# A change to a kernel

A Trainium2 kernel in raw Bass. Each change is traced through the code before it is run; then its result is given, and at the end why.

## The inputs

The reference program's inputs, by name, type and shape:

~~~text
L0_attn_x: float32 [4, 1024, 512]
L0_attn_wq: float32 [512, 512]
L0_attn_bq: float32 [512]
L0_attn_wk: float32 [512, 512]
L0_attn_bk: float32 [512]
L0_attn_wv: float32 [512, 512]
L0_attn_bv: float32 [512]
L0_attn_wo: float32 [512, 512]
L0_attn_bo: float32 [512]
L0_ffn_gate_up_packed: int32 [2816, 64]
L0_ffn_gate_up_scales: float16 [4, 2816]
L0_ffn_down_packed: int32 [512, 176]
L0_ffn_down_scales: float16 [11, 512]
L0_c: float32 [4, 512]
L0_wmod: float32 [512, 3072]
~~~

## The kernel

This version passes the check below. Parts that the changes do not touch are left out, as marked.

~~~python
from contextlib import ExitStack
import concourse.bass as bass
from concourse import mybir
F32 = mybir.dt.float32
F32R = mybir.dt.float32r
F16 = mybir.dt.float16
I32 = mybir.dt.int32
ALU = mybir.AluOpType
ACT = mybir.ActivationFunctionType
P = 128
BATCH = 4
SEQ = 1024
D = 512
HEADS = 16
DK = D // HEADS
KC = D // P
TOK = 512
TT = TOK // P
JB = SEQ // TOK
INNER = 1408
FC = INNER // P
NIB = 8
WPG = P // NIB
XW = D + 2
# ... lines 25 to 31 stand in the diff
        return
    eng.wait_ge(sem, value)
class Steps:
    def __init__(self, eng, sem, per_round):
        self.eng, self.sem, self.per_round = eng, sem, per_round
    def start(self, rnd):
        self.base, self.n = rnd * self.per_round, 0
    def mark(self, ins):
        ins.then_inc(self.sem, 1)
        self.n += 1
        return self.base + self.n
    def link(self, ins):
        self.eng.wait_ge(self.sem, self.mark(ins))
    def end(self):
        assert self.n == self.per_round, self.n
def inverse_sqrt_guess(nc, steps, out, work, src, scale, eps):
    v, a, h = work
    steps.link(nc.vector.tensor_scalar(v, src, scale, eps, ALU.mult, ALU.add))
    nc.vector.tensor_scalar(h, v, -0.5, None, ALU.mult)
    steps.link(nc.vector.tensor_scalar(a.bitcast(I32), v.bitcast(I32), 1, None, ALU.arith_shift_right))
# ... lines 52 to 61 left out
def split_matmul(nc, out, parts, start_first, stop_last):
    for i, (stationary, moving) in enumerate(parts):
        last = nc.tensor.matmul(out, stationary, moving, start=start_first and i == 0,
                                stop=stop_last and i == len(parts) - 1)
    return last
def adaln_block(nc, x, wq_t, wk_t, wv_t, wo_t, bq, bk, bv, bo, gu_down_words, gu_scales, down_scales,
                c_t, wmod, consts, shifts, out):
    mod_cols_dram = nc.dram_tensor("mod_cols", (BATCH, P, 4 * KC), F32).ap()
    gate_rows_dram = nc.dram_tensor("gate_rows", (BATCH, 2, D), F32).ap()
# ... lines 71 to 73 left out
    with ExitStack() as ctx:
        const_sb = ctx.enter_context(nc.sbuf_tensor("const_sb", [P, C_END], F32))
        banks = [ctx.enter_context(nc.psum_tensor(f"bank{i}", [P, 512], F32)) for i in range(8)]
# ... lines 77 to 104 left out
                then = ff["tensor"](pe)
                att["tensor"](pe, then)
                then["blocks"]()
def attention(nc, ctx, memory, banks, const_sb, x_blocks, x2_dram, mod_cols_dram, gate_rows_dram,
# ... lines 109 to 115 stand in the diff
    def sem(name):
        return ctx.enter_context(nc.semaphore(name))
    weights = {n: (sb(f"{n}_hi", [P, KC, D], F32R), sb(f"{n}_lo", [P, KC, D], F32R)) for n in ("wq", "wk", "wv")}
    wq, wk, wv = weights["wq"], weights["wk"], weights["wv"]
    bq_sb = sb("bq_sb", [P, KC])
    bq_neg = sb("bq_neg", [P, KC])
    bk_rows = sb("bk_rows", [LO_ROW + 1, D], F32R)
    ones_rows = sb("ones_rows", [LO_ROW + 1, P], F32R)
# ... lines 124 to 127 left out
    h_full = [sb(f"h_full{i}", [P, TOK]) for i in range(2)]
    h_hi, h_lo = sb("h_hi", [P, KC, TOK], F32R), sb("h_lo", [P, KC, TOK], F32R)
# ... lines 130 to 132 left out
    q_exp = [sb(f"q_exp{i}", [P, TOK]) for i in range(2)]
    c_sb = sb("c_sb", [P, KC, BATCH])
    silu_c = sb("silu_c", [P, KC, BATCH])
    mod_cols = sb("mod_cols_sb", [P, BATCH, 4 * KC])
    bk_raw = sb("bk_raw", [1, D])
    stats = sb("stats", [P, TT, 6])
    moments = sb("moments", [P, 3, TT])
# ... lines 140 to 152 stand in the diff
        raw = [start_sb(f"{n}_raw", [P, KC, D]) for n in ("wk", "wv", "wq")]
        wmod_sb = start_sb("wmod_sb", [P, KC, 6 * D])
        mod_rows = [start_sb(f"mod_rows{i}", [BATCH, 2 * D]) for i in range(2)]
        gate_rows = raw[2][0:BATCH, 0:2, :].rearrange("b two d -> b (two d)")
        rows_sign = mod_rows[1]
    q_sb = [sb(f"q_sb{j}", [P, KC, TOK]) for j in range(JB)]
    m_hi, m_lo = sb("m_hi", [P, KC, D], F32R), sb("m_lo", [P, KC, D], F32R)
    qn_hi, qn_lo = sb("qn_hi", [P, KC, TOK], F32R), sb("qn_lo", [P, KC, TOK], F32R)
    m_full = [sb(f"m_full{i}", [P, D]) for i in range(2)]
    qn_full = [sb(f"qn_full{i}", [P, TOK]) for i in range(2)]
# ... lines 163 to 169 stand in the diff
    kv_psum = banks[4:6]
    den = banks[6]
    spread = banks[7]
    c_loaded, consts_loaded, bk_loaded, bq_loaded, late_loaded = (
        sem("c_loaded"), sem("consts_loaded"), sem("bk_loaded"), sem("bq_loaded"), sem("late_loaded"))
    raw_loaded = [sem(f"raw_loaded{i}") for i in range(3)]
    wmod_loaded = [sem(f"wmod_loaded{i}") for i in range(2)]
    silu_done, rows_done, rows_ready, cols_done, cols_ready, gates_ready, mod_saved = (
        sem("silu_done"), sem("rows_done"), sem("rows_ready"), sem("cols_done"), sem("cols_ready"),
        sem("gates_ready"), sem("mod_saved"))
    zeroed, small_ready, hi_ready, lo_ready, gate_steps = (
        sem("zeroed"), sem("small_ready"), sem("hi_ready"), sem("lo_ready"), sem("gate_steps"))
    x_loaded = [sem(f"x_loaded{j}") for j in range(JB)]
    mod_loaded = sem("mod_loaded")
    ga_loaded = sem("ga_loaded")
    x2_loaded = [sem(f"x2_loaded{j}") for j in range(JB)]
    x2_stored = [sem(f"x2_stored{j}") for j in range(JB)]
    norm_ready, xn_ready, turned, h_full_ready, h_ready = (
        sem("norm_ready"), sem("xn_ready"), sem("turned"), sem("h_full_ready"), sem("h_ready"))
    k_product, v_product, q_product, m_product, o_product = (
        sem("k_product"), sem("v_product"), sem("q_product"), sem("m_product"), sem("o_product"))
    k_exp_ready, k_ready, v_ready, q_exp_ready, q_ready = (
        sem("k_exp_ready"), sem("k_ready"), sem("v_ready"), sem("q_exp_ready"), sem("q_ready"))
    k_relu_ready, q_relu_ready = sem("k_relu_ready"), sem("q_relu_ready")
    kv_tile, heads_ready, kv_ready, kv_turned, kv_t_ready = (
        sem("kv_tile"), sem("heads_ready"), sem("kv_ready"), sem("kv_turned"), sem("kv_t_ready"))
    m_read, m_ready = sem("m_read"), sem("m_ready")
# ... lines 197 to 203 stand in the diff
    NT = JB * TT
    NC = JB * KC
    def rounds(eng, emit):
        emit(0, None, True)
        with eng.Fori(1, BATCH - 1) as b:
            emit(b, b - 1, True)
        emit(BATCH - 1, BATCH - 2, False)
        emit(None, BATCH - 1, False)
# ... lines 212 to 217 left out
    def sync(sp, then):
# ... lines 219 to 231 left out
        def load_leaving(e, last=False):
# ... lines 233 to 249 left out
        sp.dma_start(raw[1][:], wv_t.rearrange("(k p) n -> p k n", p=P)).then_inc(raw_loaded[1], 16)
# ... lines 251 to 253 left out
        for b in range(BATCH):
            sp.dma_start(mod_cols_dram[b], mod_cols[:, b, :]).then_inc(mod_saved, 16)
        sp.wait_ge(gates_ready, 1)
        sp.dma_start(gate_rows_dram.rearrange("b two d -> b (two d)"), gate_rows).then_inc(mod_saved, 16)
        sp.wait_ge(mod_saved, 16 * (BATCH + 1))
        with sp.Fori(1, BATCH) as b:
            load_batch(b)
            load_leaving(b - 1)
        load_leaving(BATCH - 1, last=True)
        for j in range(JB):
            store(sp, BATCH - 1, j)
    def gpsimd(pool, then):
        for j in range(JB):
            nc.gpsimd.memset(credit[:, j:j + 1], 0.0).then_inc(x2_stored[j], 16)
# ... lines 268 to 274 stand in the diff
        def emit(b, e, more):
            if e is None:
                return
            pool.wait_ge(ga_loaded, 16 * (e + 1))
            pool.wait_ge(x2_biased, JB * e + 1)
            nc.gpsimd.tensor_tensor(ga_bo[:], ga_all[:], bo_all[:], ALU.mult).then_inc(ga_bo_ready, 1)
            pool.wait_ge(ga_bo_ready, e + 2)
            for j in range(JB):
                pool.wait_ge(x2_loaded[j], 16 * (e + 1))
                for t in range(TT):
                    last = nc.gpsimd.tensor_tensor(x2[j][:, t, 0:D], x2[j][:, t, 0:D], ga_bo[:], ALU.add)
                last.then_inc(x2_biased, 1)
        rounds(pool, emit)
    def scalar(act, then):
        def normalize(b, j):
            act.wait_ge(norm_ready, b * JB + j + 1)
            for t in range(TT):
                nc.scalar.activation(x_in[j][:, t, :], x_in[j][:, t, :], ACT.Identity,
                                     bias=shift[:, t:t + 1], scale=rstd[:, t:t + 1]).then_inc(xn_ready, 1)
# ... lines 294 to 305 left out
        def take_kv(b, j, t):
# ... lines 307 to 309 left out
            nc.scalar.activation(k_exp[t % 2][:], prod[0][:], ACT.Relu, scale=-1.0).then_inc(k_relu_ready, 1)
# ... lines 311 to 315 left out
            nc.scalar.activation(v_sb[t % 2][:, :, 0:P], prod[1][:].rearrange("p (g n) -> p g n", g=KC),
                                 ACT.Copy).then_inc(v_ready, 1)
        def take_q(b, j, k):
# ... lines 319 to 321 left out
            nc.scalar.activation(q_exp[k % 2][:], prod[k % 2][:], ACT.Relu, scale=-1.0,
                                 bias=bq_neg[:, k:k + 1]).then_inc(q_relu_ready, 1)
            act.wait_ge(q_relu_ready, n + 1)
            nc.scalar.activation(q_exp[k % 2][:], q_exp[k % 2][:], ACT.Exp, scale=-1.0
                                 ).then_inc(q_exp_ready, 1)
        def split_weights(i, name):
            act.wait_ge(raw_loaded[i], 16)
            nc.scalar.activation(weights[name][0][:], raw[i][:], ACT.Copy).then_inc(hi_ready, 1)
        act.dma_start(const_sb[:], consts).then_inc(consts_loaded, 16)
        act.dma_start(bk_raw[:], bk).then_inc(bk_loaded, 16)
        act.dma_start(bq_sb[:], bq).then_inc(bq_loaded, 16)
        act.dma_start(raw[0][:], wk_t.rearrange("(k p) n -> p k n", p=P)).then_inc(raw_loaded[0], 16)
        act.dma_start(raw[2][:], wq_t.rearrange("(k p) n -> p k n", p=P)).then_inc(raw_loaded[2], 16)
# ... lines 335 to 337 left out
        act.wait_ge(c_loaded, 16)
        nc.scalar.activation(silu_c[:], c_sb[:], ACT.Silu).then_inc(silu_done, 1)
        act.wait_ge(bk_loaded, 16)
# ... lines 341 to 347 stand in the diff
                                 ACT.Identity, bias=const_sb[r:r + 1, C_MASK + r:C_MASK + r + 1],
                                 scale=0.0).then_inc(small_ready, 1)
        act.wait_ge(bq_loaded, 16)
        nc.scalar.activation(bq_neg[:], bq_sb[:], ACT.Copy, scale=-1.0
                             ).then_inc(small_ready, 1)
        split_weights(0, "wk")
        normalize(0, 0)
        split_weights(1, "wv")
        for c in range(KC):
            modulate(0, 0, c)
        split_weights(2, "wq")
        act.wait_ge(small_ready, 5)
        act.wait_ge(ones_set, 2)
        def emit(b, e, more):
            for j in range(JB):
                next_in = b is not None and (j + 1 < JB or more)
                if b is not None:
                    for t in range(TT):
# ... lines 366 to 378 left out
        rounds(act, emit)
    def vector(dve, then):
        norms = Steps(dve, norm_steps, 16)
# ... lines 382 to 388 stand in the diff
            nc.vector.tensor_tensor(apart, stats[:, :, 1], stats[:, :, 4], ALU.subtract)
            steps.link(nc.vector.tensor_tensor(spread_sq, stats[:, :, 2], stats[:, :, 5], ALU.add))
            steps.link(nc.vector.tensor_tensor(apart, apart, apart, ALU.mult))
            steps.link(nc.vector.scalar_tensor_tensor(spread_sq, apart, D / 4, spread_sq, ALU.mult, ALU.add))
            inverse_sqrt(nc, steps, rstd_out, work, spread_sq, 1.0 / D, LN_EPS)
            return nc.vector.scalar_tensor_tensor(shift_out, both, -0.5, rstd_out, ALU.mult, ALU.mult)
# ... lines 395 to 405 left out
        def split_h(b, j, c):
# ... lines 407 to 410 left out
            nc.vector.tensor_tensor(h_lo[:, c, :], h_full[c % 2][:], h_hi[:, c, :].bitcast(F32),
                                    ALU.subtract).then_inc(h_ready, 1)
        def finish_kv(b):
            dve.wait_ge(kv_tile, NT * (b + 1))
            kvs.start(b)
            for i in range(2):
                last = nc.vector.tensor_copy(
                    k_sum[:, 2 * i:2 * i + 2], kv_psum[i][:, 0:2 * VW].rearrange("p (g n) -> p g n", g=2)[:, :, P])
            kvs.link(last)
            for k in range(KC):
                nc.vector.tensor_scalar(k_sum_heads[:, k, :], head_mask[:, k, :], k_sum[:, k:k + 1], None,
                                        ALU.mult).then_inc(heads_ready, 1)
            marks = []
            for k in range(KC):
                at = (k % 2) * VW
                marks.append(kvs.mark(nc.vector.scalar_tensor_tensor(
                    kv_sb[:, k, :], bv_all[:, k * P:(k + 1) * P], k_sum[:, k:k + 1],
                    kv_psum[k // 2][:, at:at + P], ALU.mult, ALU.add)))
            for k in range(KC):
                dve.wait_ge(kv_steps, marks[k])
                nc.vector.tensor_tensor(kv_sb[:, k, :], kv_sb[:, k, :], mask, ALU.mult).then_inc(kv_ready, 1)
            kvs.end()
        def take_k(b, j, t):
# ... lines 434 to 436 left out
            nc.vector.scalar_tensor_tensor(k_sb[t % 2][:], prod[0][:], 0.0, k_exp[t % 2][:],
                                           ALU.max, ALU.add).then_inc(k_ready, 1)
        def take_q(b, j, k):
            n = b * NC + j * KC + k
            dve.wait_ge(q_relu_ready, n + 1)
            qs.link(nc.vector.tensor_scalar(q_sb[j][:, k, :], prod[k % 2][:],
                                            bq_sb[:, k:k + 1], 0.0, ALU.add, ALU.max))
            dve.wait_ge(q_exp_ready, n + 1)
            nc.vector.tensor_tensor(q_sb[j][:, k, :], q_exp[k % 2][:], q_sb[j][:, k, :],
                                    ALU.add).then_inc(q_ready, 1)
# ... lines 447 to 458 stand in the diff
            dve.wait_ge(m_product, KC * e + k + 1)
            if k >= 2:
                dve.wait_ge(m_ready, KC * e + k - 1)
            nc.vector.tensor_tensor(m_full[k % 2][:], spread[:], ga_all[:], ALU.mult).then_inc(m_read, 1)
            dve.wait_ge(m_read, KC * e + k + 1)
            outs.link(nc.vector.tensor_copy(m_hi[:, k, :], m_full[k % 2][:]))
            nc.vector.tensor_tensor(m_lo[:, k, :], m_full[k % 2][:], m_hi[:, k, :].bitcast(F32),
                                    ALU.subtract).then_inc(m_ready, 1)
        def scale_q(e, j, k):
            n = e * NC + j * KC + k
            dve.wait_ge(spread_ready, n + 1)
            if k >= 2:
                dve.wait_ge(qn_ready, n - 1)
            nc.vector.tensor_tensor(qn_full[k % 2][:], q_sb[j][:, k, :], spread[:], ALU.mult).then_inc(spread_read, 1)
            dve.wait_ge(spread_read, n + 1)
            outs.link(nc.vector.tensor_copy(qn_hi[:, k, :], qn_full[k % 2][:]))
            nc.vector.tensor_tensor(qn_lo[:, k, :], qn_full[k % 2][:], qn_hi[:, k, :].bitcast(F32),
                                    ALU.subtract).then_inc(qn_ready, 1)
        def take_o(e, j, t):
            n = e * NT + j * TT + t
            if t == 0:
                dve.wait_ge(x2_biased, e * JB + j + 2)
            dve.wait_ge(o_product, n + 1)
            nc.vector.tensor_tensor(x2[j][:, t, 0:D], prod[t % 2][:], x2[j][:, t, 0:D],
                                    ALU.add).then_inc(o_read, 1)
            dve.wait_ge(o_read, n + 3)
            return outs.mark(nc.vector.bn_stats(stats[:, t, :], x2[j][:, t, 0:D]))
        gates = Steps(dve, gate_steps, 3)
        def take_rows(i):
            dve.wait_ge(rows_done, 2 * (i + 1))
            wait(dve, cols_done, i - 1)
            nc.vector.tensor_copy(mod_rows[i % 2][:, 0:D], den[0:BATCH, :]).then_inc(rows_ready, 1)
            nc.vector.tensor_scalar(mod_rows[i % 2][:, D:2 * D], spread[0:BATCH, :], 1.0 if i < 2 else 0.0, None,
                                    ALU.add).then_inc(rows_ready, 1)
        def take_cols(i):
            dve.wait_ge(cols_done, i + 1)
            src = prod[1][:, 0:2 * KC * BATCH].rearrange("p (c b) -> p b c", b=BATCH)
            nc.vector.tensor_copy(mod_cols[:, :, 2 * KC * i:2 * KC * (i + 1)], src).then_inc(cols_ready, 1)
            nc.vector.tensor_copy(mod_now[:, 2 * KC * i:2 * KC * (i + 1)], src[:, 0, :]).then_inc(cols_ready, 1)
        def make_gates():
            gates.start(0)
            g = mod_rows[0][:]
            dve.wait_ge(rows_ready, 6)
            dve.wait_ge(lo_ready, 3)
            gates.link(nc.vector.scalar_tensor_tensor(gate_rows, g, -1.0, g, ALU.mult, ALU.max))
            gates.link(nc.vector.tensor_scalar(gate_rows, gate_rows, 0.25, None, ALU.max))
            gates.link(nc.vector.tensor_scalar(rows_sign[:], g, 0.0, 2.0, ALU.is_ge, ALU.mult))
            nc.vector.scalar_tensor_tensor(gate_rows, rows_sign[:], -1.0, gate_rows, ALU.add,
                                           ALU.mult).then_inc(gates_ready, 1)
        def split_weights(i, name):
            dve.wait_ge(hi_ready, i + 1)
            nc.vector.tensor_tensor(weights[name][1][:], raw[i][:], weights[name][0][:].bitcast(F32),
                                    ALU.subtract).then_inc(lo_ready, 1)
        nc.vector.memset(ones_rows[:].bitcast(F32), 0.0)
# ... lines 513 to 516 left out
        dve.wait_ge(small_ready, 1)
        nc.vector.tensor_tensor(bk_rows[LO_ROW:LO_ROW + 1, :], bk_raw[:],
                                bk_rows[0:1, :].bitcast(F32), ALU.subtract)
# ... lines 520 to 527 left out
        def emit(b, e, more):
# ... lines 529 to 534 left out
            for j in range(JB):
# ... lines 536 to 561 left out
                for t in range(TT):
                    if next_in:
                        split_h(*following(b, j), t)
                    if e is not None:
                        last = take_o(e, j, t)
# ... lines 567 to 574 left out
                if e is not None:
                    dve.wait_ge(out_steps, last)
                    normalization(outs, x2[j][:, :, D], x2[j][:, :, D + 1]).then_inc(x2_ready, 1)
            if b is not None:
                qs.end()
            if e is not None:
                outs.end()
        rounds(dve, emit)
# ... lines 583 to 590 stand in the diff
            pe.wait_ge(k_ready, n + 1)
            pe.wait_ge(v_ready, n + 1)
            for g in range(KC):
                at = (g % 2) * VW
                last = nc.tensor.matmul(kv_psum[g // 2][:, at:at + VW], k_sb[t % 2][:, g * P:(g + 1) * P],
                                        v_sb[t % 2][:, g, :], start=(j == 0 and t == 0 and g % 2 == 0),
                                        stop=(j == JB - 1 and t == TT - 1), skip_group_check=True)
            last.then_inc(kv_tile, 1)
        def turn_x(b, j, c):
# ... lines 600 to 602 left out
            for t in range(TT):
                last = nc.tensor.transpose(turn[c % 2][:, t * P:(t + 1) * P],
                                           x_in[j][:, t, c * P:(c + 1) * P], ident)
            last.then_inc(turned, 1)
        def times_wo(e, k):
            if k == 0:
                pe.wait_ge(kv_t_ready, e + 1)
            else:
                pe.wait_ge(m_read, KC * e + k)
            nc.tensor.matmul(spread[:], kv_t[:, k * P:(k + 1) * P], wo_sb[:, k, :],
                             start=True, stop=True).then_inc(m_product, 1)
        def project_kv(b, e, j, t):
# ... lines 615 to 623 left out
            if first:
                pe.wait_ge(lo_ready, 1)
# ... lines 626 to 637 left out
            if first:
                pe.wait_ge(cols_ready, 2)
                pe.wait_ge(lo_ready, 2)
# ... lines 641 to 645 left out
        def project_q(b, j, k):
            n = b * NC + j * KC + k
            s = slice(k * P, (k + 1) * P)
# ... lines 649 to 655 left out
            for c in range(KC):
                parts += [(wq[0][:, c, s], h_hi[:, c, :]), (wq[1][:, c, s], h_hi[:, c, :]),
                          (wq[0][:, c, s], h_lo[:, c, :])]
            split_matmul(nc, prod[k % 2][:], parts, True, True).then_inc(q_product, 1)
# ... lines 660 to 671 stand in the diff
            if t == 0:
                pe.wait_ge(qn_ready, e * NC + (j + 1) * KC)
                pe.wait_ge(m_ready, KC * (e + 1))
            if t >= 2 or b is None:
# ... lines 676 to 679 left out
            for k in range(KC):
                parts += [(qn_hi[:, k, s], m_hi[:, k, :]), (qn_hi[:, k, s], m_lo[:, k, :]),
                          (qn_lo[:, k, s], m_hi[:, k, :])]
            split_matmul(nc, prod[t % 2][:], parts, True, True).then_inc(o_product, 1)
        def mod_rows_product(i):
# ... lines 685 to 687 left out
            for into, section in zip((den, spread), PAIRS[i]):
                for k in range(KC):
                    last = nc.tensor.matmul(into[0:BATCH, :], silu_c[:, k, :],
                                            wmod_sb[:, k, section * D:(section + 1) * D],
                                            start=(k == 0), stop=(k == KC - 1))
                last.then_inc(rows_done, 1)
        def turn_mod(i):
            pe.wait_ge(rows_ready, 2 * (i + 1))
            for c in range(2 * KC):
                last = nc.tensor.transpose(prod[1][:, c * BATCH:(c + 1) * BATCH],
                                           mod_rows[i % 2][:, c * P:(c + 1) * P], ident[0:BATCH, 0:BATCH])
            last.then_inc(cols_done, 1)
        pe.wait_ge(silu_done, 1)
        mod_rows_product(0)
        pe.wait_ge(consts_loaded, 16)
        turn_mod(0)
        for c in range(KC):
            turn_x(0, 0, c)
        pe.wait_ge(small_ready, 4)
        def emit(b, e, more):
            if e is not None:
                pe.wait_ge(kv_ready, KC * (e + 1))
                if b is not None:
                    pe.wait_ge(h_full_ready, b * NC + KC)
                for k in range(KC):
                    last = nc.tensor.transpose(turn[0][:, k * P:(k + 1) * P], kv_sb[:, k, :], ident)
                last.then_inc(kv_turned, 1)
            for j in range(JB):
# ... lines 716 to 728 left out
                for k in range(KC):
                    if e is not None:
                        spread_recip(e, j, k)
                    if b is not None:
                        if e is None and j == 0 and k == 0:
                            pe.wait_ge(lo_ready, 3)
# ... lines 735 to 755 left out
def mlp(nc, ctx, att, banks, const_sb, words, gu_scales, down_scales, shifts, x2_dram, mod_cols_dram,
        gate_rows_dram, out_blocks):
    ident = const_sb[:, C_ID:C_ID + P]
    GU = KC * 2 * P
# ... lines 760 to 762 left out
    def sb(name, shape, dt=F32):
        return ctx.enter_context(nc.sbuf_tensor(name, shape, dt))
    def sem(name):
        return ctx.enter_context(nc.semaphore(name))
    scale16 = sb("scale16", [P, 2 * FC * KC], F16)
    scale = sb("scale", [P, 2, FC, KC])
    down_scale = [sb(f"down_scale{i}", [P, D], F16) for i in range(2)]
    shift_sb = sb("shift_sb", [P, 1], I32)
    raw = [sb(f"raw{i}", [P, GU + D], I32) for i in range(2)]
# ... lines 772 to 795 left out
    words_loaded = [sem(f"words_loaded{i}") for i in range(2)]
    scales_loaded, scale_ready, masked = sem("scales_loaded"), sem("scale_ready"), sem("masked")
    gu_ready, down_full_ready, down_hi_ready, down_ready = (
        sem("gu_ready"), sem("down_full_ready"), sem("down_hi_ready"), sem("down_ready"))
    x_loaded, mod_loaded, res_loaded, gb_loaded, out_stored = (
        sem("x2_in_loaded"), sem("mod_b_loaded"), sem("res_loaded"), sem("gb_loaded"), sem("out_stored"))
    xn_ready, turned, h_full_ready, h_hi_ready, h_ready = (
        sem("xn2_ready"), sem("turned2"), sem("h2_full_ready"), sem("h2_hi_ready"), sem("h2_ready"))
    part_done, acc_first, acc_step, silu_ready, prod_ready, hid_hi_ready, hid_ready, hid_used = (
        sem("part_done"), sem("acc_first"), sem("acc_step"), sem("silu_ready"), sem("prod_ready"),
        sem("hid_hi_ready"), sem("hid_ready"), sem("hid_used"))
    squares_ready, y_read, y_scaled, y_gated, o_ready = (
        sem("squares_ready"), sem("y_read"), sem("y_scaled"), sem("y_gated"), sem("o_ready"))
    prep_steps, rms_steps = sem("prep_steps"), sem("rms_steps")
    last_gated, last_ready, last_stored = sem("last_gated"), sem("last_ready"), sem("last_stored")
# ... lines 811 to 826 left out
    def sync(sp):
# ... lines 828 to 839 left out
        def load_words(f):
            wait(sp, gu_ready, f - 1)
            wait(sp, down_full_ready, f - 1)
            for s in range(NIB):
                sp.dma_start(raw[f % 2][s * WPG:(s + 1) * WPG, :], words[f]).then_inc(words_loaded[f % 2], 16)
            sp.dma_start(down_scale[f % 2][:], down_scales[f:f + 1, :].squeeze(0).partition_broadcast(P)
                         ).then_inc(words_loaded[f % 2], 16)
        def start():
            sp.wait_ge(att["q_ready"], BATCH * JB * KC)
            sp.wait_ge(att["kv_tile"], BATCH * JB * TT)
# ... lines 850 to 864 left out
        def blocks():
            for f in range(3, FC):
                load_words(f)
            for j in range(JB):
                sp.wait_ge(att["x2_stored"][j], 16 * (BATCH + 1))
# ... lines 870 to 879 left out
    def gpsimd(pool):
        def expand(f):
# ... lines 882 to 884 left out
            nc.gpsimd.tensor_tensor(down_full[:], half[:, GU:GU + D], down_scale[f % 2][:],
                                    ALU.mult).then_inc(down_full_ready, 1)
            pool.wait_ge(down_hi_ready, f + 1)
            nc.gpsimd.tensor_tensor(down_w[:, f, 1, :], down_full[:], down_w[:, f, 0, :].bitcast(F32),
                                    ALU.subtract).then_inc(down_ready, 1)
        def finish_out(n, t):
# ... lines 891 to 894 left out
            nc.gpsimd.tensor_tensor(o_sb[:, t, :], o_sb[:, t, :], gb_all[:], ALU.mult).then_inc(y_gated, 1)
            pool.wait_ge(y_gated, n * TT + t + 1)
            nc.gpsimd.tensor_tensor(o_sb[:, t, :], o_sb[:, t, :], x_res[:, t, 0:D],
                                    ALU.add).then_inc(o_ready, 1)
# ... lines 899 to 902 left out
        def emit(n, par, last):
# ... lines 904 to 907 left out
            for f in range(FC):
# ... lines 909 to 913 left out
                nc.gpsimd.tensor_tensor(hid_lo[s][:], gate[s][:], hid_hi[s][:].bitcast(F32),
                                        ALU.subtract).then_inc(hid_ready, 1)
# ... lines 916 to 920 left out
    def scalar(act):
        def expand(f):
            act.wait_ge(masked, f + 1)
            half = raw[f % 2][:].bitcast(F16).rearrange("p (n two) -> p n two", two=2)[:, :, 1]
            nc.scalar.activation(gu_w[:, f, :, :, :].rearrange("p g u n -> p (g u n)"), half[:, 0:GU],
                                 ACT.Copy, scale=FP4_SCALE).then_inc(gu_ready, 1)
            act.wait_ge(down_full_ready, f + 1)
            nc.scalar.activation(down_w[:, f, 0, :], down_full[:], ACT.Copy).then_inc(down_hi_ready, 1)
# ... lines 929 to 935 left out
        def modulate(n, c, i):
# ... lines 937 to 939 left out
            nc.scalar.activation(h_full[c % 2][:], part[i][:], ACT.Identity,
                                 bias=mod_now[:, 2 * KC + c:2 * KC + c + 1],
                                 scale=mod_now[:, 3 * KC + c:3 * KC + c + 1]).then_inc(h_full_ready, 1)
# ... lines 943 to 951 left out
        def scale_y(n, t):
            act.wait_ge(rms_steps, 12 * (n + 1))
            wait(act, out_stored, 16 * n)
            nc.scalar.activation(o_sb[:, t, :], y_sb[:, t, :], ACT.Copy,
                                 scale=rms[:, t:t + 1]).then_inc(y_scaled, 1)
# ... lines 957 to 960 left out
        def hidden_hi(q, s):
            act.wait_ge(prod_ready, q + 1)
            wait(act, hid_used, (q - 1) * TT)
            nc.scalar.activation(hid_hi[s][:], gate[s][:], ACT.Copy).then_inc(hid_hi_ready, 1)
        def start():
            act.wait_ge(att["kv_tile"], BATCH * JB * TT)
# ... lines 967 to 971 left out
        def emit(n, par, last):
            first = isinstance(n, int) and n == 0
            for f in range(FC):
# ... lines 975 to 980 left out
                for u in range(2):
                    act.wait_ge(part_done, 8 * q + u + 1)
                    wait(act, prod_ready, q - 1)
                    if first and f == 0:
                        act.wait_ge(scale_ready, 1)
                        act.wait_ge(att["o_read"], BATCH * JB * TT + 2)
                    nc.scalar.activation(acc[s][u][:], part[u][:], ACT.Identity,
                                         scale=scale[:, u, f, 0:1]).then_inc(acc_first, 1)
# ... lines 989 to 1019 left out
    def vector(dve):
        prep = Steps(dve, prep_steps, 2 * FC)
        outs = Steps(dve, rms_steps, 12)
# ... lines 1023 to 1029 left out
        def split(n, c, par):
# ... lines 1031 to 1033 left out
            nc.vector.tensor_tensor(h_lo[par][:, c, :], h_full[c % 2][:], h_hi[par][:, c, :].bitcast(F32),
                                    ALU.subtract).then_inc(h_ready, 1)
# ... lines 1036 to 1045 left out
        def take_scales():
            dve.wait_ge(scales_loaded, 32)
            nc.vector.tensor_copy(scale[:].rearrange("p u f g -> p (u f g)"), scale16[:]).then_inc(scale_ready, 1)
        def product(q, s):
            dve.wait_ge(silu_ready, q + 1)
            dve.wait_ge(acc_step, 6 * q + 6)
            nc.vector.tensor_tensor(gate[s][:], gate[s][:], acc[s][1][:], ALU.mult).then_inc(prod_ready, 1)
        def emit(n, par, last):
            first = isinstance(n, int) and n == 0
            for f in range(FC):
# ... lines 1056 to 1059 left out
                for g in range(1, KC):
                    for u in range(2):
# ... lines 1062 to 1066 left out
                        nc.vector.scalar_tensor_tensor(acc[s][u][:], part[(2 * g + u) % 4][:],
                                                       scale[:, u, f, g:g + 1], acc[s][u][:],
                                                       ALU.mult, ALU.add).then_inc(acc_step, 1)
# ... lines 1070 to 1077 left out
        def finish():
# ... lines 1079 to 1084 left out
            for t in range(TT):
                dve.wait_ge(y_read, (NB - 1) * TT + t + 1)
                nc.vector.scalar_tensor_tensor(o_last[:, t, :], y_sb[:, t, :], rms[:, t:t + 1], gb_all[:],
                                               ALU.mult, ALU.mult).then_inc(last_gated, 1)
                dve.wait_ge(last_gated, t + 1)
                nc.vector.tensor_tensor(o_last[:, t, :], o_last[:, t, :], x_res[:, t, 0:D],
                                        ALU.add).then_inc(last_ready, 1)
        return dict(unpack=unpack, take_scales=take_scales, split=split,
                               blocks=lambda: pairs(dve, emit, finish))
    def tensor(pe):
# ... lines 1095 to 1098 left out
        def transposes(n, c, i):
# ... lines 1100 to 1102 left out
            for t in range(TT):
                last = nc.tensor.transpose(part[i][:, t * P:(t + 1) * P],
                                           xn[:, t, c].rearrange("p s a -> p (s a)"), ident)
            last.then_inc(turned, 1)
# ... lines 1107 to 1123 left out
        def start():
            pe.wait_ge(att["h_full_ready"], BATCH * JB * KC)
            for c in range(KC):
                transposes(0, c, c)
        def emit(n, par, last):
# ... lines 1129 to 1133 left out
            for f in range(FC):
# ... lines 1135 to 1137 left out
                for i in range(KC):
                    gate_up(q, f, par, i)
                    if f >= LAG:
                        if f == LAG:
                            if first:
                                pe.wait_ge(att["o_read"], BATCH * JB * TT + 2)
# ... lines 1144 to 1149 left out
                    if i == 0 and not last and TURN_AT <= f < TURN_AT + KC:
# ... lines 1151 to 1157 left out
def kernel(**inputs):
    import numpy as np
    import concourse.bacc as bacc
    from concourse.bass_utils import run_bass_kernel_spmd
    a = {name: np.asarray(value) for name, value in inputs.items()}
    order = np.arange(P).reshape(WPG, NIB).T.reshape(-1)
    consts = np.zeros((P, C_END), np.float32)
    consts[:, C_ID:C_ID + P] = np.eye(P)
# ... lines 1166 to 1175 stand in the diff
        wmod[:, section] = wmod[:, section][:, :, order]
    gu = a["L0_ffn_gate_up_packed"].reshape(2, FC, P, KC, WPG)[:, :, order]
    gu = gu.transpose(1, 4, 3, 0, 2).reshape(FC, WPG, KC * 2 * P)
    down = a["L0_ffn_down_packed"].reshape(D, FC, WPG).transpose(1, 2, 0)
    gu_scales = a["L0_ffn_gate_up_scales"].reshape(KC, 2, FC, P)[:, :, :, order].transpose(3, 1, 2, 0)
    arrays = {
        "x": a["L0_attn_x"].reshape(BATCH * SEQ, D),
        "wq_t": a["L0_attn_wq"].T, "wk_t": a["L0_attn_wk"].T, "wv_t": a["L0_attn_wv"].T, "wo_t": a["L0_attn_wo"].T,
        "bq": a["L0_attn_bq"].reshape(KC, P).T, "bk": a["L0_attn_bk"].reshape(1, D),
        "bv": a["L0_attn_bv"], "bo": a["L0_attn_bo"],
        "gu_down_words": np.concatenate([gu, down], axis=2),
        "gu_scales": gu_scales.reshape(P, 2 * FC * KC),
        "down_scales": a["L0_ffn_down_scales"],
        "c_t": a["L0_c"].T.reshape(KC, P, BATCH).transpose(1, 0, 2),
        "wmod": wmod.reshape(D, 6 * D),
        "consts": consts, "shifts": shifts,
# ... lines 1192 to 1201 left out
~~~

## The check

Each version is built for the chip and then run in the instruction-level simulator with its race detector on. The run must end, and the outputs must be finite and agree with the reference within bounds. A version can fail by a data race, a semaphore race, a deadlock, NaN or inf, wrong values, a read of memory that it has not written, or a refusal by the build. The simulator fills memory that was never written with NaN and refuses most reads of bytes that still belong to an earlier tile.

## Change 1, to the kernel above

~~~diff
--- before.py
+++ after.py
@@ -25,7 +25,10 @@
 LN_EPS = 1e-5
 RMS_EPS = 1e-6
 DEN_EPS = 1e-8
-C_ID, C_MASK, C_HEAD, C_SEL, C_END = 0, P, 2 * P, 2 * P + KC * HEADS, 2 * P + KC * HEADS + D
+QUAD = P // 4
+C_ID, C_MASK, C_HEAD, C_SEL = 0, P, 2 * P, 2 * P + KC * QUAD
+C_PART = C_SEL + D
+C_END = C_PART + 2
 LO_ROW = 32
 def wait(eng, sem, value):
     if isinstance(value, int) and value <= 0:
@@ -109,7 +112,7 @@
               wq_t, wk_t, wv_t, wo_t, bq, bk, bv, bo, c_t, wmod, consts):
     ident = const_sb[:, C_ID:C_ID + P]
     mask = const_sb[:, C_MASK:C_MASK + P]
-    head_mask = const_sb[:, C_HEAD:C_SEL].rearrange("p (k h) -> p k h", h=HEADS)
+    head_mask = const_sb[:, C_HEAD:C_SEL].rearrange("p (k h) -> p k h", h=QUAD)
     VW = P + 1
     def sb(name, shape, dt=F32):
         return memory.enter_context(nc.sbuf_tensor(name, shape, dt))
@@ -140,13 +143,14 @@
     work = [sb(f"rsqrt_work{i}", [P, TT])[:] for i in range(3)]
     credit = sb("credit", [P, 5])
     k_sum = sb("k_sum", [P, KC])
-    k_sum_heads = sb("k_sum_heads", [P, KC, HEADS])
+    k_sum_heads = sb("k_sum_heads", [P, KC, QUAD])
     kv_sb = sb("kv_sb", [P, KC, P])
-    recip_rows = sb("recip_rows", [LO_ROW + HEADS, TOK], F32R)
+    recip_hi = sb("recip_hi", [P, P], F32R)
+    recip_rows = sb("recip_rows", [P, P], F32R)
     wo_sb = sb("wo_sb", [P, KC, D])
     bv_all = sb("bv_all", [P, D])
     bo_all = sb("bo_all", [P, D])
-    head_rows = sb("head_rows", [LO_ROW + HEADS, D], F32R)
+    head_rows = sb("head_rows", [P, D], F32R)
     with ExitStack() as start_memory:
         def start_sb(name, shape):
             return start_memory.enter_context(nc.sbuf_tensor(name, shape, F32))
@@ -163,7 +167,7 @@
     ga_all = sb("ga_all", [P, D])
     ga_bo = sb("ga_bo", [P, D])
     kv_t = sb("kv_t", [P, D])
-    recip = sb("recip", [HEADS, TOK])
+    recip = sb("recip", [P, P])
     x2 = [sb(f"x2_{j}", [P, TT, XW]) for j in range(JB)]
     turn = banks[0:2]
     prod = banks[2:4]
@@ -197,7 +201,7 @@
     den_product, recip_ready, spread_ready, spread_read, qn_ready = (
         sem("den_product"), sem("recip_ready"), sem("spread_ready"), sem("spread_read"), sem("qn_ready"))
     ga_bo_ready, x2_biased, o_read, x2_ready = sem("ga_bo_ready"), sem("x2_biased"), sem("o_read"), sem("x2_ready")
-    ones_set, zero_set = sem("ones_set"), sem("zero_set")
+    ones_set = sem("ones_set")
     norm_steps, kv_steps, q_steps, split_steps, out_steps = (
         sem("norm_steps"), sem("kv_steps"), sem("q_steps"), sem("split_steps"), sem("out_steps"))
     PAIRS = ((0, 1), (3, 4), (2, 5))
@@ -268,7 +272,6 @@
         nc.gpsimd.memset(credit[:, 2:3], 0.0).then_inc(ga_bo_ready, 1)
         nc.gpsimd.memset(credit[:, 3:4], 0.0).then_inc(x2_biased, 1)
         nc.gpsimd.memset(credit[:, 4:5], 0.0).then_inc(o_read, 2)
-        nc.gpsimd.memset(recip_rows[:].bitcast(F32), 0.0).then_inc(zero_set, 1)
         for i in range(2):
             nc.gpsimd.memset(v_sb[i][:, :, P:VW], 1.0).then_inc(ones_set, 1)
         pool.wait_ge(late_loaded, 48)
@@ -341,7 +344,7 @@
         act.wait_ge(zeroed, 1)
         nc.scalar.activation(bk_rows[0:1, :], bk_raw[:], ACT.Copy).then_inc(small_ready, 1)
         act.wait_ge(consts_loaded, 16)
-        nc.scalar.activation(head_rows[:], const_sb[0:LO_ROW + HEADS, C_SEL:C_END], ACT.Copy
+        nc.scalar.activation(head_rows[:], const_sb[:, C_SEL:C_SEL + D], ACT.Copy
                              ).then_inc(small_ready, 1)
         for r in (0, LO_ROW):
             nc.scalar.activation(ones_rows[r:r + 1, :], const_sb[r:r + 1, C_ID:C_ID + P],
@@ -382,7 +385,7 @@
         kvs = Steps(dve, kv_steps, 1 + KC)
         qs = Steps(dve, q_steps, JB * KC)
         splits = Steps(dve, split_steps, KC)
-        outs = Steps(dve, out_steps, KC + JB * (2 + KC + TT + 15))
+        outs = Steps(dve, out_steps, KC + JB * (4 + KC + TT + 15))
         def normalization(steps, rstd_out, shift_out):
             both, apart, spread_sq = moments[:, 0, :], moments[:, 1, :], moments[:, 2, :]
             nc.vector.tensor_tensor(both, stats[:, :, 1], stats[:, :, 4], ALU.add)
@@ -447,12 +450,12 @@
         def reciprocal(e, j):
             n = e * JB + j
             dve.wait_ge(den_product, n + 1)
-            outs.link(nc.vector.tensor_scalar(recip[:], den[0:HEADS, :], DEN_EPS, None, ALU.add))
+            outs.link(nc.vector.tensor_scalar(recip[:], den[:, 0:P], DEN_EPS, None, ALU.add))
             outs.link(nc.vector.reciprocal(recip[:], recip[:]))
-            nc.vector.tensor_copy(recip_rows[0:HEADS, :], recip[:]).then_inc(recip_ready, 1)
-            dve.wait_ge(recip_ready, 2 * n + 1)
-            nc.vector.tensor_tensor(recip_rows[LO_ROW:LO_ROW + HEADS, :], recip[:],
-                                    recip_rows[0:HEADS, :].bitcast(F32), ALU.subtract).then_inc(recip_ready, 1)
+            outs.link(nc.vector.tensor_copy(recip_hi[:], recip[:]))
+            outs.link(nc.vector.tensor_scalar(recip[:], recip[:], const_sb[:, C_PART + 1:C_PART + 2], None, ALU.mult))
+            nc.vector.scalar_tensor_tensor(recip_rows[:], recip_hi[:].bitcast(F32), const_sb[:, C_PART:C_PART + 1],
+                                           recip[:], ALU.mult, ALU.add).then_inc(recip_ready, 1)
         def split_m(e, k):
             if k == 0:
                 dve.wait_ge(ga_loaded, 16 * (e + 1))
@@ -583,8 +586,9 @@
     def tensor(pe, then):
         def denominators(e, j):
             for k in range(KC):
-                last = nc.tensor.matmul(den[0:HEADS, :], k_sum_heads[:, k, :], q_sb[j][:, k, :],
-                                        start=(k == 0), stop=(k == KC - 1))
+                for t in range(TT):
+                    last = nc.tensor.matmul(den[t * QUAD:(t + 1) * QUAD, 0:P], k_sum_heads[:, k, :],
+                                            q_sb[j][:, k, t * P:(t + 1) * P], start=(k == 0), stop=(k == KC - 1))
             last.then_inc(den_product, 1)
         def key_value(b, j, t):
             n = b * NT + j * TT + t
@@ -660,12 +664,15 @@
         def spread_recip(e, j, k):
             n = e * NC + j * KC + k
             if k == 0:
-                pe.wait_ge(recip_ready, 2 * (e * JB + j + 1))
+                pe.wait_ge(recip_ready, e * JB + j + 1)
                 pe.wait_ge(m_read, KC * (e + 1))
             else:
                 pe.wait_ge(spread_read, n)
-            nc.tensor.matmul(spread[:], head_rows[:, k * P:(k + 1) * P], recip_rows[:],
-                             start=True, stop=True).then_inc(spread_ready, 1)
+            for t in range(TT):
+                q = slice(t * QUAD, (t + 1) * QUAD)
+                last = nc.tensor.matmul(spread[:, t * P:(t + 1) * P], head_rows[q, k * P:(k + 1) * P],
+                                        recip_rows[q, :], start=True, stop=True)
+            last.then_inc(spread_ready, 1)
         def times_m(b, e, j, t):
             n = e * NT + j * TT + t
             s = slice(t * P, (t + 1) * P)
@@ -1166,10 +1173,11 @@
     head = np.arange(P) // DK
     consts[:, C_MASK:C_MASK + P] = head[:, None] == head[None, :]
     for k in range(KC):
-        one = (k * (P // DK) + head)[:, None] == np.arange(HEADS)[None, :]
-        consts[:, C_HEAD + k * HEADS:C_HEAD + (k + 1) * HEADS] = one
-        for row in (0, LO_ROW):
-            consts[row:row + HEADS, C_SEL + k * P:C_SEL + (k + 1) * P] = one.T
+        one = (k * (P // DK) + head)[:, None] == (np.arange(QUAD) % HEADS)[None, :]
+        consts[:, C_HEAD + k * QUAD:C_HEAD + (k + 1) * QUAD] = one
+        consts[:, C_SEL + k * P:C_SEL + (k + 1) * P] = np.tile(one.T, (P // QUAD, 1))
+    low = np.arange(P) % QUAD >= HEADS
+    consts[:, C_PART], consts[:, C_PART + 1] = np.where(low, -1, 1), low
     shifts = (28 - 4 * (np.arange(P) // WPG)).astype(np.int32).reshape(P, 1)
     wmod = a["L0_wmod"].reshape(D, 6, KC, P).copy()
     for section in (3, 4):
~~~

### Trace

1. Hunks in order.
- Constants: `QUAD` = 32; the head mask grows from 4·16 to 4·32 columns; `C_PART` adds two columns.
- `head_mask` and `k_sum_heads` become 32 wide per k.
- `recip_hi` [128,128] is new; `recip_rows` becomes [128,128]; `head_rows` becomes [128,512]; `recip` becomes [128,128].
- `zero_set` and the Pool memset of `recip_rows` are removed.
- ScalarE fills all 128 rows of `head_rows`.
- The `outs` count takes 4 instead of 2 per j.
- `reciprocal` runs on `den[:, 0:P]` and increments `recip_ready` once.
- `denominators` issues 16 matmuls into quadrants of bank 6.
- `spread_recip` waits on the new count and issues four K=32 matmuls into bank 7.
- The host constants follow the new layout.

2. Constants. C_HEAD = 256, C_SEL = 256+128 = 384, C_PART = 896, C_END = 898. `one` is [128,32] with head index modulo 16, and its transpose tiled four times fills 128 rows of C_SEL. Rows with `p % 32 >= 16` get (-1, 1), the others (1, 0). `const_sb` is [P, C_END], so both pointer scalars are inside it. One `consts` DMA writes all of this.

3. `k_sum_heads[:, k, :]` is written [128,32] from `head_mask[:, k, :]`, with `heads_ready` counted per k as before. Widths agree.

4. `denominators`. For k=0, t=0 the output is `den[0:32, 0:128]`; t=3 gives `den[96:128, 0:128]`; the last is k=3, t=3. Does `start=(k == 0)` for t=1 clear the group of t=0? The zero region is the bank times the quadrants written, and each t has its own quadrant, so four open groups stay independent. M is exactly 32, so no row of a written quadrant is left unwritten. Do the four outputs collide in bank 6? These are column tiles with K=128; the Trainium skill's PSUM page permits different column tiles in one bank on disjoint partitions. Start partitions 0/32/64/96 are the permitted ones. Matmuls complete in order, so the single increment on the last one covers all 16.

5. `reciprocal`. All of `den[:, 0:P]` has been written. On high rows: `recip_hi*1 + recip*0` = hi. On low rows: `recip_hi*(-1) + recip` = lo. Both halves of a quadrant hold the same denominators, because the mask repeats modulo 16. Each read follows an `outs.link` of its producer: add, reciprocal, copy and scale make four. The constant is KC + JB·(4+KC+TT+15), up by two, which matches the two extra links. The assertion in `end` holds.

6. `recip_ready` now rises by one per j. First trip e=0, j=0: PE waits for 1. e=0, j=1: 2. Last, e=3, j=1: 8, and eight increments exist. Any use of this semaphore in the left-out lines cannot be seen.

7. Removed memset. Old rows 16 to 31 of `recip_rows` needed zeros; now the DVE instruction writes all 128 rows, and `head_rows` is also written over 128 rows. Nothing reads unwritten bytes. No printed line waits on `zero_set`; a left-out one cannot be judged.

8. Rewriting `recip_rows` and `den`. `recip_rows` for the next j is written after `den_product`, and PE fires that in matmul order. The PE order of `denominators` against `spread_recip` lies in left-out lines; the old code had the same single buffers.

9. Space. `recip_rows` drops 1536 B and `recip` 1536 B, `recip_hi` adds 512, `k_sum_heads` 256 and constants 264: a net saving. The smaller `recip` moves `x2` down 1536 B over the start-up region. By the printed sizes `x2_1` would now begin in the tail of `wmod_sb`. Is that load ordered? SP waits for `gates_ready`, which follows `rows_ready` 6, hence all six `rows_done` products reading `wmod_sb`. That orders it.

10. `spread_recip`. For t=0: stationary `head_rows[0:32, ...]`, moving `recip_rows[0:32, :]`, output `spread[:, 0:128]`. For t=1: rows 32:64, output `spread[:, 128:256]`. t=3: rows 96:128, output columns 384:512. Values: each block sums hi and lo of the right head, and column n of block t is token t·128+n, as `scale_q` wants. Does a later `start=True` harm an earlier block? It clears bits, not data, and nothing accumulates, so the data stays.

11. Do these four run at the same time? The operands' start partitions 0, 32, 64, 96 put them in row tiles (0,0), (32,0), (64,0), (96,0). All four write partitions 0-127 of one bank, `spread` = `banks[7]`. The loop has no wait between them; only `last.then_inc(spread_ready, 1)` follows. The Trainium skill's TensorE page says such row tiles run concurrently, starting about 4 ns apart, while 128 columns take at least 53 ns. Start and end order remain, but the streams overlap. The PSUM page says different row tiles must not access one bank at once, that software must keep them apart, and that two such writes into one bank × quadrant raise `PSUM_COLLISION` at four or more fp32 columns. Disjoint columns do not help, because the conflict is by bank × quadrant.

12. Can any line close this? `pe.wait_ge(spread_read, n)` stands before the group, not inside it. The old single matmul used one row tile, rows 0:48. The other printed row-limited products, such as `turn_mod` with `mod_rows` at partition 0, all start at row 0, so the passing kernel never had this pair. Nothing closes it.

13. Remaining. All VectorE and ScalarE operands begin at partition 0; `recip_hi` and `recip_rows` are F32R, written by compute instructions. Arithmetic and counts look right.

14. Weighing. The one open fault is the group of four row-tile writes into bank 7, met at e=0, j=0, k=0 on every schedule. Column-tiled `denominators` is legal by contrast. The forecast is a PSUM bank conflict; the doubt is whether the detector models concurrency between row tiles, since without that the values should come out right.

Verdict before the run: it fails with a data race (chance of passing: 30 in 100).

### Result

The version failed with a data race.

~~~text
PsumBankConflict: PSUM bank conflict (core 0): PE WRITE(bank7) and the earlier PE WRITE(bank7) both use PSUM bank 7, partitions 0-31, and nothing orders them: the earlier instruction is PE instruction #553 and engine PE is only synchronized with PE instructions through #548. PSUM collision: two Tensor Engine matmuls from different row tiles (stationary operands at SBUF partitions 0 and 32, tiling mode 32x128) write the same PSUM bank quadrant (partitions 0-127 and 0-127) without ordering. The PE array runs different row tiles of one tiling mode concurrently; on trn2 this is NRT error 1004 (PSUM_COLLISION) at 4 or more fp32 columns per matmul and silently wrong sums at 1-2 columns.
Prior Instruction I-7685 :  PE Matmult wait:S[m_read]>=R[PE_tmp_7493] out=[dt.float32@bank7_set:[[512, 128], [1, 128]]] in=[dt.float32r@recip_rows_set:[[128, 32], [1, 128]], dt.float32r@head_rows_set:[[512, 32], [1, 128]]] start_tensor_calc=True stop_tensor_calc=True tile_size=(32, 128) tile_position=(0, 0) 
Current Instruction I-7686 :  PE Matmult out=[dt.float32@bank7_set+128:[[512, 128], [1, 128]]] in=[dt.float32r@recip_rows_set+4096:[[128, 32], [1, 128]], dt.float32r@head_rows_set+16384:[[512, 32], [1, 128]]] start_tensor_calc=True stop_tensor_calc=True tile_size=(32, 128) tile_position=(32, 0) 
~~~

## Trying a fix

Step 11 found this fault. I-7685 and I-7686 are the t=0 and t=1 matmuls of `spread_recip`, tile positions (0, 0) and (32, 0), both writing bank 7; PE is synchronized only through #548, not #553. The repair tried here puts a completion wait between neighbouring blocks, so that the four-quadrant layout can stay.

~~~diff
--- before.py
+++ after.py
@@ -202,5 +202,5 @@
         sem("den_product"), sem("recip_ready"), sem("spread_ready"), sem("spread_read"), sem("qn_ready"))
     ga_bo_ready, x2_biased, o_read, x2_ready = sem("ga_bo_ready"), sem("x2_biased"), sem("o_read"), sem("x2_ready")
-    ones_set = sem("ones_set")
+    ones_set, spread_part = sem("ones_set"), sem("spread_part")
     norm_steps, kv_steps, q_steps, split_steps, out_steps = (
         sem("norm_steps"), sem("kv_steps"), sem("q_steps"), sem("split_steps"), sem("out_steps"))
@@ -671,6 +671,10 @@
             for t in range(TT):
                 q = slice(t * QUAD, (t + 1) * QUAD)
+                if t > 0:
+                    pe.wait_ge(spread_part, (TT - 1) * n + t)
                 last = nc.tensor.matmul(spread[:, t * P:(t + 1) * P], head_rows[q, k * P:(k + 1) * P],
                                         recip_rows[q, :], start=True, stop=True)
+                if t < TT - 1:
+                    last.then_inc(spread_part, 1)
             last.then_inc(spread_ready, 1)
         def times_m(b, e, j, t):
~~~

Blocks 0, 1 and 2 each raise `spread_part`, and the next block waits for 3n+t, so no two row tiles overlap within a group. Block 3 reaches the next group through `spread_ready` and `spread_read`; at k=0 that order likely follows from the old read-before-overwrite order. The total is 96, and no count elsewhere changes. The remaining risk is an error in later values or in left-out code that the stop at the first group hid; the arithmetic of the new layout makes that small. Chance of passing: 88 in 100.

The patched version passed the check.

The pass bears out the row-tile fault; the patched version was not run on a chip. The patch cures it: each of blocks 1 to 3 waits for its predecessor's completion. It gives up the overlap of the four row tiles and keeps the quadrant layout. The forecast's order into the next k=0 group, marked likely, was a guess at left-out lines; no run tested that order alone. The printed code shows no second place to mend.

## Why change 1 failed

The rule is in the Trainium skill's PSUM page: software must keep different row tiles from accessing one bank × quadrant at the same time, and issue order does not do that. Before the change, one matmul over rows 0 to 47 filled `spread`, so its columns came from a single row tile.

A chip would be harmed too: each matmul writes 128 fp32 columns, and the page records error 1004 from four columns upward. This kernel on a chip: not run.

The trace in hindsight. The forecast was right, and step 11 decided it. Step 13 is false where it says "All VectorE and ScalarE operands begin at partition 0": `bk_rows[LO_ROW:LO_ROW + 1, :]` and `ones_rows[r:r + 1, :]` with r = `LO_ROW` start at partition 32; the new operands do start at 0. Step 5's "up by two" is true only of the term for one j: the whole constant rises by four, as do the links over the two j. Step 12's "the passing kernel never had this pair" rests on left-out lines, since several matmul groups are not printed. Steps 6, 7, 8 and 9 also lean on left-out lines for other uses of `recip_ready` and `zero_set`, for PE order and for the `x2` loads. The first result settles step 14's doubt: the detector models concurrent row tiles. The patched version's pass agrees with step 14 that the values come out right.

To carry over. When a change splits one matmul into several whose operands start at different partition quadrants, check whether their outputs share a PSUM bank and quadrant with no completion wait between them; disjoint columns and in-order completion do not protect different row tiles.
